# A change to a kernel

A Trainium2 kernel in Tile for eight cores. Each change is traced through the code before it is run; then its result is given, and at the end why.

## The inputs

From the reference program:

~~~python
kernel_name = 'mk_adaln_ffn_d1_seqx_r4_beae27'
~~~

The reference program's inputs, by name, type and shape, before any split over the cores:

~~~text
x: bfloat16 [8, 256, 512]
cond_2048: bfloat16 [8, 512]
L0_cond_W_emb: bfloat16 [512, 1024]
L0_cond_b_emb: bfloat16 [1024]
L0_cond_g_norm: bfloat16 [512]
L0_cond_W_qkv: bfloat16 [512, 1536]
L0_cond_g_q: bfloat16 [32]
L0_cond_g_k: bfloat16 [32]
L0_cond_W_out: bfloat16 [512, 512]
L0_ffn_norm_w: bfloat16 [512]
L0_ffn_gate_w: bfloat16 [32, 512]
L0_ffn_w13: bfloat16 [32, 512, 512]
L0_ffn_w2: bfloat16 [32, 256, 512]
L0_ffn_shared_gate_w: bfloat16 [512, 256]
L0_ffn_shared_up_w: bfloat16 [512, 256]
L0_ffn_shared_down_w: bfloat16 [256, 512]
~~~

## The kernel

This version passes the check below. Parts that the changes do not touch are left out, as marked.

~~~python
from concourse import bass, mybir
from concourse.masks import make_identity
from concourse.kernels.custom_comms.operand import get_peer_info
from concourse.libnrt import PhysicalAddress
from concourse.replica_groups import logical_to_physical_core_id
from concourse.kernels.custom_comms.mesh import tile_mesh_allgather_device
BF = mybir.dt.bfloat16
F32 = mybir.dt.float32
I32 = mybir.dt.int32
AF = mybir.ActivationFunctionType
OP = mybir.AluOpType
AX = mybir.AxisListType
GROUPS = [list(range(8))]
EPS = 1e-6
NE = 32
CAP = 512
NS = 9
BIG = 3.0e38
SAFE = 60.0
def input_shard_spec():
    b = ("core_a", "core_b", "hbm")
    return {"x": (b, None, None), "cond_2048": (b, None)}
def kernel(tc, ins, outs):
    nc = tc.nc
    out = outs[0]
    pid = nc.vector.partition_id()
    pe, act, dve, pool, sp = nc.tensor, nc.scalar, nc.vector, nc.gpsimd, nc.sync
    with tc.sbuf_pool(name="c", bufs=1) as c, tc.sbuf_pool(name="w", bufs=2) as w:
        vecs = c.tile([18, 128], BF, name="vecs")
        x_sb = c.tile([128, 2, 512], BF, name="x_sb")
# ... lines 31 to 37 stand in the diff
            sp.dma_start(out=vecs[16 + i:17 + i, :].rearrange("o (r d) -> o r d", r=4),
                          in_=ins[nm][:].unsqueeze(0).unsqueeze(0).to_broadcast([1, 4, 32]))
        vec2 = c.tile([4, 128], BF, name="vec2")
        pool.dma_start(out=vec2[:], in_=ins["L0_ffn_norm_w"][:].rearrange("(k p) -> k p", p=128))
        gw = c.tile([32, 512], BF, name="gw")
# ... lines 43 to 52 stand in the diff
        wshd = c.tile([128, 2, 512], BF, name="wshd")
        sp.dma_start(out=wshd[:], in_=ins["L0_ffn_shared_down_w"][:, :].rearrange("(k p) f -> p k f", p=128))
        epsc = c.tile([128, 1], F32, name="epsc")
        dve.memset(epsc[:], EPS)
        act.preload_act_table_set("natural_log_exp_and_others")
        ones = c.tile([128, 128], BF, name="ones")
# ... lines 59 to 71 stand in the diff
        iota = c.tile([128, 32], F32, name="iota")
        pool.iota(iota[:], [[1, 32]], base=0, channel_multiplier=0, allow_small_or_imprecise_dtypes=True)
        iotap = c.tile([128, 1], BF, name="iotap")
        pool.iota(iotap[:], [[0, 1]], base=0, channel_multiplier=1, allow_small_or_imprecise_dtypes=True)
        iotaq = c.tile([128, 1], BF, name="iotaq")
        pool.iota(iotaq[:], [[0, 1]], base=-32, channel_multiplier=1, allow_small_or_imprecise_dtypes=True)
        back = c.tile([128, 2], BF, name="back")
        pool.iota(back[:], [[-128, 2]], base=256, channel_multiplier=-1, allow_small_or_imprecise_dtypes=True)
        eo1 = c.tile([128, 4, 33], BF, name="eo1")
        pool.memset(eo1[:], 0.0)
        sus = [c.tile([128, 2, 257], BF, name=f"su{i}") for i in range(3)]
        for su in sus:
            dve.memset(su[:, :, 256:257], 0.0)
        ramp = c.tile([128, 16], F32, name="ramp")
        dve.memset(ramp[:, 0:8], 1.0 / 128)
        dve.memset(ramp[:, 8:16], 0.0)
        before = c.tile([128, 8], BF, name="before")
        dve.tensor_copy(out=before[:], in_=ramp[:, bass.ds(8 - pid, 8)])
        vau = c.tile([128, 2, 16, 33], BF, name="vau")
        dve.memset(vau[:, :, :, 32:33], 1.0)
        lg = c.tile([128, 2, 36], F32, name="lg")
        dve.memset(lg[:, :, 32:36], BIG)
        S = c.tile([128, 2, 32], BF, name="S")
# ... lines 95 to 102 stand in the diff
        cols = c.tile([128, 22], F32, name="cols")
        with tc.psum_pool(name="pa", bufs=2) as pa:
            def tq(shape=(128, 2, 256), dt=F32):
                return pa.tile(list(shape), dt, tag="pq", name="pq")
            def sm(shape, dt=F32):
                return pa.tile(list(shape), dt, tag="sm", name="sm")
            warm = pa.tile([128, 512], F32, tag="po", name="warm", bufs=1)
            wr = w.tile([128, 512], BF, name="wr", bufs=1)
            dve.memset(wr[:], 0.0)
            for i in range(9):
                pe.matmul(warm[:], ones[:], wr[:], start=True, stop=True)
            pv = sm((128, 18), BF)
            pe.transpose(pv[:], vecs[:], ident[0:18, 0:18])
# ... lines 116 to 126 stand in the diff
                scr = w.tile([128, 512], BF, name="scr")
# ... lines 128 to 134 stand in the diff
            pxts = []
            for k in range(4):
                if k % 2 == 0:
                    pxt = pa.tile([128, 2, 256], BF, tag="sc", name="pxt", bufs=3)
                    pxts.append(pxt)
                for t in range(2):
                    pe.transpose(pxt[:, k % 2, 128 * t:128 * t + 128], xn[:, t, 128 * k:128 * k + 128], ident[:])
            pss = sm((128, 8))
            for m in (4, 5, 6, 7, 0, 1, 2, 3):
                for k in range(4):
# ... lines 145 to 151 stand in the diff
            dve.scalar_tensor_tensor(out=gs[:], in0=ss[:, 0:4], scalar=1.0, in1=cols[:, 12:16], op0=OP.add, op1=OP.mult)
            xnT = c.tile([128, 4, 256], BF, name="xnT")
            for k in (0, 2, 1, 3):
                src = pxts[k // 2][:, k % 2, :]
                if k >= 2:
                    act.activation(out=xnT[:, k, :], in_=src, func=AF.Identity, scale=gs[:, k:k + 1], bias=ss[:, 4 + k:5 + k])
# ... lines 158 to 244 stand in the diff
            dve.tensor_mul(out=gn[:], in0=pg[:], in1=cols[:, 18:22].unsqueeze(2).to_broadcast([128, 4, 32]))
            gh = c.tile([128, 4, 2, 32], BF, name="gh")
# ... lines 247 to 275 stand in the diff
            dve.tensor_single_scalar(out=unsafe[:], in_=pun[:], scalar=0.0, op=OP.is_gt)
            flag = nc.values_load(unsafe[0:1, 0:1], min_val=0, max_val=1)
            with tc.If(flag > 0):
                mx = c.tile([128, 2, 16], F32, name="mx")
                for h in range(16):
                    hh = slice(32 * (h % 4), 32 * (h % 4) + 32)
                    pm = tq()
                    for t in range(2):
                        pe.matmul(pm[:, t, :], qkn[hh, h // 4, 0, 128 * t:128 * t + 128], qkn[hh, h // 4, 1, :],
                                  start=True, stop=True)
                    dve.reduce_max(out=mx[:, :, h:h + 1], in_=pm[:], axis=AX.X)
                mxr = c.tile([128, 2, 4, 32], BF, name="mxr")
                dve.memset(mxr[:], 0.0)
                for r in range(4):
                    dve.tensor_scalar_mul(out=mxr[:, :, r, 0:16], in0=mx[:], scalar1=-1.0)
                pmt = sm((128, 256), BF)
                for t in range(2):
                    pe.transpose(pmt[:, 128 * t:128 * t + 128], mxr[:, t, :, :].rearrange("p r h -> p (r h)"), ident[:])
# ... lines 294 to 300 stand in the diff
                return ps.tile(list(shape), dt, tag="mm", name="mm")
            psr = mm((128, 2, 32))
            for t in range(2):
                for k in range(4):
                    for z in range(2):
                        pe.matmul(psr[:, t, :], oT[:, k, 128 * t:128 * t + 128], mr[:, k, z, :],
                                  start=(k == 0 and z == 0), stop=(k == 3 and z == 1))
            pops = [mm((128, 2, 256)) for _ in range(2)]
            sq2 = c.tile([128, 4, 256], BF, name="sq2")
            def outproj(j):
                dst = pops[j // 2][:, j % 2, :]
                for k in range(4):
                    pe.matmul(dst, wout[:, k, 128 * j:128 * j + 128], oT[:, k, :], start=(k == 0), stop=False)
                pe.matmul(dst, ident[:], oT[:, j, :], start=False, stop=True)
# ... lines 315 to 321 stand in the diff
            for t in range(2):
                dve.max(out=m8[:, t, :], in_=lg[:, t, :])
            for t in range(2):
                dve.match_replace(out=lr[:, t, :], in_to_replace=m8[:, t, :], in_values=lg[:, t, :], imm_value=-BIG)
            mask = c.tile([128, 2, 32], BF, name="mask")
            dve.tensor_single_scalar(out=mask[:], in_=lr[:, :, 0:32], scalar=-BIG, op=OP.is_equal)
# ... lines 328 to 333 stand in the diff
            actv = c.tile([32, 1], BF, name="actv")
            dve.tensor_single_scalar(out=actv[:], in_=pcb[0:32, 32:33], scalar=0.0, op=OP.is_gt)
            actf = c.tile([32, 1], F32, name="actf")
            dve.tensor_copy(out=actf[:], in_=actv[:])
            cnt = c.tile([128, 32], BF, name="cnt")
            dve.tensor_copy(out=cnt[:], in_=pcb[:, 0:32])
            call = c.tile([128, 8, 32], BF, name="call")
            tile_mesh_allgather_device(tc, call[:], cnt[:], "R p f -> S p R f", replica_groups=GROUPS)
            act.activation(out=sq2[:, 2:4, :], in_=pops[1][:], func=AF.Square)
            pe.matmul(pcb[0:32, 34:35], tri[0:32, 0:32], actv[:], start=True, stop=True)
            dve.tensor_scalar(out=S[0:32, 0, :], in0=iota[0:32, :], scalar1=pcb[0:32, 34:35], scalar2=actf[:],
                              op0=OP.is_equal, op1=OP.mult)
            pe.matmul(pcb[0:1, 36:68], iotap[0:32, :], S[0:32, 0, :], start=True, stop=True)
            pe.matmul(pcb[0:1, 68:69], actv[:], ones[0:32, 0:1], start=True, stop=True)
            pe.matmul(pcb[0:1, 72:104], iotaq[0:32, :], S[0:32, 0, :], start=True, stop=True)
            eid = c.tile([1, 33], I32, name="eid")
            dve.tensor_copy(out=eid[:], in_=pcb[0:1, 36:69])
            eidw = c.tile([1, 32], I32, name="eidw")
            dve.tensor_scalar(out=eidw[:], in0=pcb[0:1, 72:104], scalar1=32.0, scalar2=None, op0=OP.add)
            ld = c.tile([128, 2, 32], F32, name="ld")
            dve.tensor_tensor(out=ld[:], in0=lg[:, :, 0:32], in1=m8[:, :, 4:5].to_broadcast([128, 2, 32]), op=OP.subtract)
            def loadw(eng, src, wp, tag, bufs, name):
                shape, nm = ([128, 4, 512], "L0_ffn_w13") if name == "w13" else ([128, 2, 512], "L0_ffn_w2")
                wt_ = wp.tile(shape, BF, name=name, tag=name + tag, bufs=bufs)
                ereg = src if not isinstance(src, bass.AP) else eng.value_load(src, min_val=0, max_val=NE - 1)
                eng.dma_start(out=wt_[:], in_=ins[nm][bass.ds(ereg, 1), :, :].rearrange("o (k p) f -> p (o k) f", p=128))
                return wt_
            w13s, w2s = [], []
            for j in range(NS):
# ... lines 363 to 385 stand in the diff
                    pe.matmul(ys[t][:], oT[:, k, 128 * t:128 * t + 128], wout[:, k, :], start=(k == 0), stop=False, skip_group_check=True)
            xo = c.tile([128, 2, 512], F32, name="xo")
            pool.tensor_add(out=xo[:], in0=x_sb[:], in1=o_tok[:])
            prk = mm((128, 2, 32))
            for t in range(2):
                if t:
                    pe.matmul(prk[:, 1, :], ones[:], mask[:, 0, :], start=True, stop=False)
                pe.matmul(prk[:, t, :], tri[:], mask[:, t, :], start=not t, stop=False)
                for r in range(8):
                    pe.matmul(prk[:, t, :], before[:, r:r + 1].to_broadcast([128, 128]), call[:, r, :], start=False, stop=(r == 7))
            ee = c.tile([128, 2, 32], F32, name="ee")
            for t in range(2):
                act.activation(out=ee[:, t, :], in_=ld[:, t, :], func=AF.Exp, scale=rht[:, t:t + 1])
            dum = c.tile([1, 2], F32, name="dum")
            act.activation(out=dum[:], in_=ee[0:1, :, 0], func=AF.Silu)
            em = c.tile([128, 2, 32], F32, name="em")
            dve.tensor_mul(out=em[:], in0=ee[:], in1=mask[:])
            den = c.tile([128, 2], F32, name="den")
            dve.reduce_sum(out=den[:], in_=em[:], axis=AX.X)
            rden = c.tile([128, 2, 1], F32, name="rden")
            dve.reciprocal(out=rden[:, :, 0], in_=den[:])
            wt = c.tile([128, 2, 32], F32, name="wt")
            dve.tensor_mul(out=wt[:], in0=em[:], in1=rden[:].to_broadcast([128, 2, 32]))
            dve.scalar_tensor_tensor(out=wkd[:, :, 0:32], in0=prk[:], scalar=float(CAP), in1=wt[:], op0=OP.is_lt, op1=OP.mult)
            dve.scalar_tensor_tensor(out=wkd[:, :, 32:64], in0=prk[:], scalar=float(CAP), in1=wt[:], op0=OP.is_ge, op1=OP.mult)
            star = c.tile([128, 2, 32], BF, name="star")
            dve.scalar_tensor_tensor(out=star[:], in0=prk[:], scalar=float(CAP - 1), in1=mask[:], op0=OP.is_equal, op1=OP.mult)
            def gu_mm(w13):
                pgg, pu = mm((128, 2, 256)), mm((128, 2, 256))
                for p, o in ((pgg, 0), (pu, 256)):
                    for i in range(2):
                        for k in range(4):
                            pe.matmul(p[:, i, :], w13[:, k, o + 128 * i:o + 128 * i + 128], hT[:, k, :], start=(k == 0), stop=(k == 3))
                sg = w.tile([128, 2, 256], F32, name="sg")
                act.activation(out=sg[:], in_=pgg[:], func=AF.Silu)
                return pu, sg
            def silu_up(w13, dst):
                pu, sg = gu_mm(w13)
                dve.tensor_mul(out=dst, in0=pu[:], in1=sg[:])
            a_sh = c.tile([128, 2, 256], BF, name="a_sh")
            pu_sh, sg_sh = gu_mm(wsh)
            pw = mm((128, 256), BF)
            for t in range(2):
                pe.transpose(pw[:, 128 * t:128 * t + 128], wkd[:, t, :], ident[:])
            pse = mm((32, 40))
            for t in range(2):
                pe.matmul(pse[:, 0:1], star[:, t, :], back[:, t:t + 1], start=(t == 0), stop=(t == 1))
            sidx = c.tile([32, 1], BF, name="sidx")
            dve.tensor_scalar(out=sidx[:], in0=pse[:, 0:1], scalar1=-1.0, scalar2=256.0, op0=OP.mult, op1=OP.add)
            wT = c.tile([128, 256], BF, name="wT")
            dve.tensor_copy(out=wT[:], in_=pw[:])
            pe.matmul(pse[0:1, 4:36], sidx[:], S[0:32, 0, :], start=True, stop=True)
            sid = c.tile([1, 32], I32, name="sid")
            dve.tensor_copy(out=sid[:], in_=pse[0:1, 4:36])
            dve.tensor_mul(out=a_sh[:], in0=pu_sh[:], in1=sg_sh[:])
            wds = c.tile([32, 256], BF, name="wds")
            dve.tensor_copy(out=wds[:], in_=wT[32:64, :])
            def weigh(n, js, a, asl):
                su = sus[n % 3]
                pwb = mm((128, 256))
                pe.matmul(pwb[:], S[:, 0, js].to_broadcast([128, 128]), wT[:], start=True, stop=True)
                dve.tensor_mul(out=a, in0=su[:, :, 0:256], in1=pwb[:].unsqueeze(1).to_broadcast([128, 2, 256]))
                sreg = pool.value_load(sid[0:1, js], min_val=0, max_val=256)
                pool.tensor_copy(out=asl, in_=su[:, :, bass.ds(sreg, 1)])
            def star_out(js, w2, asl, peo):
                for k in range(4):
                    for i in range(2):
                        pe.matmul(peo[:, k:k + 1], w2[:, i, 128 * k:128 * k + 128], asl[:, i, :], start=(i == 0), stop=(i == 1))
            def star_reg(js):
                return act.value_load(eidw[0:1, js], min_val=0, max_val=32)
            def star_put(ereg, peo):
                act.copy(out=eo1[:, :, bass.ds(ereg, 1)], in_=peo)
            nact = nc.values_load(eid[0:1, 32:33], min_val=0, max_val=NE)
            with tc.If(nact > NS):
                with tc.For_i(NS, nact, 1) as j:
                    w13 = loadw(sp, eid[0:1, bass.ds(j, 1)], w, "x", 2, "w13")
                    w2 = loadw(sp, eid[0:1, bass.ds(j, 1)], w, "x", 2, "w2")
                    a = w.tile([128, 2, 256], BF, name="ax")
                    asl = w.tile([128, 2, 1], BF, name="asl")
                    silu_up(w13, sus[2][:, :, 0:256])
                    weigh(2, bass.ds(j, 1), a[:], asl[:])
                    pex = mm((128, 4))
                    star_out(bass.ds(j, 1), w2, asl, pex)
                    star_put(star_reg(bass.ds(j, 1)), pex[:].unsqueeze(2))
# ... lines 470 to 477 left out
            for j in range(NS):
                if j == NS - 1:
                    peo = mm((128, EARLY, 4))
                    for i in range(EARLY):
                        star_out(slice(i, i + 1), w2s[i], asls[i], peo[:, i, :])
                silu_up(w13s[j], sus[j % 3][:, :, 0:256])
                if j == NS - 1:
                    for i in range(EARLY):
                        star_put(regs[i], peo[:, i, :].unsqueeze(2))
                weigh(j, slice(j, j + 1), acts[j][:], asls[j][:])
                regs.append(star_reg(slice(j, j + 1)))
            pairs = [(a_sh, wshd)] + [(acts[j], w2s[j]) for j in range(NS)]
            def down(q, lo, hi, c0=0, c1=256, stop=False):
                t, h = q // 2, slice(256 * (q % 2) + c0, 256 * (q % 2) + c1)
# ... lines 492 to 496 left out
            peo = mm((128, NS - EARLY, 4))
            for j in range(EARLY, NS):
                if j == NS - 1:
                    down(0, 0, 4)
                star_out(slice(j, j + 1), w2s[j], asls[j], peo[:, j - EARLY, :])
            for j in range(EARLY, NS):
                star_put(regs[j], peo[:, j - EARLY, :].unsqueeze(2))
# ... lines 504 to 510 left out
            peb = mm((32, 512), BF)
            for k in range(4):
                pe.transpose(peb[:, 128 * k:128 * k + 128], eoT[:, k, 0:32], ident[:])
# ... lines 514 to 519 left out
            yalls = [c.tile([128, 8, b - a], BF, name=f"yall{n}") for n, (t, a, b) in enumerate(pieces)]
            ybs = [c.tile([128, b - a], BF, name=f"yb{n}") for n, (t, a, b) in enumerate(pieces)]
            fix(0, slice(0, 256), True)
            fix(0, slice(256, 512), True)
            fix(1, slice(0, 512), False)
            for n, (t, a, b) in enumerate(pieces):
# ... lines 526 to 530 left out
            with tc.collective(replica_groups=GROUPS, shared_outs=[y[:] for y in yalls], sems=len(pieces)) as cc:
                for arm in tc.SwitchCoreId([mybir.EngineType.Pool, mybir.EngineType.SP]):
# ... lines 533 to 538 left out
                    for q, (t, a, b) in enumerate(pieces):
                        dst = out[:, 128 * t:128 * t + 128, a:b].rearrange("r p f -> p r f")
                        if rank == 0:
                            sp.dma_start(out=dst[:, 0, :], in_=ybs[q][:])
                            cc.wait_inc(cc.sems[q], sum(bin(m).count("1") for m in masks[1:]), acquire=[yalls[q][:]])
                            sp.dma_start(out=dst[:, 1:8, :], in_=yalls[q][:, 1:8, :])
# ... lines 545 to 547 left out
~~~

## The check

Each version is built for the chip and then run in the instruction-level simulator with its race detector on. The run must end, and the outputs must be finite and agree with the reference within bounds. A version can fail by a data race, a semaphore race, a deadlock, NaN or inf, wrong values, a read of memory that it has not written, or a refusal by the build. The simulator fills memory that was never written with NaN and refuses most reads of bytes that still belong to an earlier tile. Tile gives a tile its slot at its first write; tiles of one tag take their slots in the order in which the code first writes them, while other ready work may be reordered; a deadlock over slots is found when the kernel is built.

## Change 1, to the kernel above

~~~diff
--- before.py
+++ after.py
@@ -31,7 +31,8 @@
         sp.dma_start(out=x_sb[:], in_=ins["x"][0].rearrange("(c p) f -> p c f", p=128))
         act.dma_start(out=vecs[0:4, :], in_=ins["cond_2048"][0, :].rearrange("(k p) -> k p", p=128))
         wemb = c.tile([128, 4, 1024], BF, name="wemb")
-        sp.dma_start(out=wemb[:], in_=ins["L0_cond_W_emb"][:, :].rearrange("(k p) f -> p k f", p=128))
+        for o in (512, 0):
+            sp.dma_start(out=wemb[:, :, o:o + 512], in_=ins["L0_cond_W_emb"][:, o:o + 512].rearrange("(k p) f -> p k f", p=128))
         act.dma_start(out=vecs[4:12, :], in_=ins["L0_cond_b_emb"][:].rearrange("(k p) -> k p", p=128))
         act.dma_start(out=vecs[12:16, :], in_=ins["L0_cond_g_norm"][:].rearrange("(k p) -> k p", p=128))
         for i, nm in ((0, "L0_cond_g_q"), (1, "L0_cond_g_k")):
@@ -43,10 +44,11 @@
         pool.dma_start(out=gw[:], in_=ins["L0_ffn_gate_w"][:, :])
         wqkv = c.tile([128, 4, 3, 512], BF, name="wqkv")
         wq_src = ins["L0_cond_W_qkv"][:, :].rearrange("(k p) f -> p k f", p=128)
-        for i in range(3):
+        for i in range(2):
             sp.dma_start(out=wqkv[:, :, i, :], in_=wq_src[:, :, 512 * i:512 * i + 512])
         wout = c.tile([128, 4, 512], BF, name="wout")
         sp.dma_start(out=wout[:], in_=ins["L0_cond_W_out"][:, :].rearrange("(k p) f -> p k f", p=128))
+        sp.dma_start(out=wqkv[:, :, 2, :], in_=wq_src[:, :, 1024:1536])
         wsh = c.tile([128, 4, 512], BF, name="wsh")
         sp.dma_start(out=wsh[:, :, 0:256], in_=ins["L0_ffn_shared_gate_w"][:, :].rearrange("(k p) f -> p k f", p=128))
         sp.dma_start(out=wsh[:, :, 256:512], in_=ins["L0_ffn_shared_up_w"][:, :].rearrange("(k p) f -> p k f", p=128))
@@ -59,13 +61,13 @@
         dve.memset(ones[:], 1.0)
         ident = c.tile([128, 128], BF, name="ident")
         make_identity(nc, ident[:])
-        selw = c.tile([128, 144], BF, name="selw")
+        selw = c.tile([128, 28], BF, name="selw")
         dve.memset(selw[:], 0.0)
         for r in range(4):
-            dve.memset(selw[32 * r:32 * r + 32, 16 + r:17 + r], 1.0)
-        def sel(i, j):
-            o = 16 - 8 * i - 4 * j
-            return selw[:, o:o + 128]
+            dve.memset(selw[32 * r:32 * r + 32, 12 + r:13 + r], 1.0)
+        def sel(j, t):
+            o = 12 - 8 * j - 4 * t
+            return selw[:, o:o + 16]
         tri = c.tile([128, 128], BF, name="tri")
         pool.affine_select(out=tri[:], in_=ones[:], pattern=[[1, 128]], compare_op=OP.is_gt, fill=0.0,
                            base=0, channel_multiplier=-1)
@@ -95,8 +97,8 @@
         dve.memset(S[:], 0.0)
         wkd = c.tile([128, 2, 128], BF, name="wkd")
         dve.memset(wkd[:], 0.0)
-        def rsqrt(dst, src, tmp, scale):
-            act.activation(out=tmp, in_=src, func=AF.Ln, bias=epsc[:], scale=scale)
+        def rsqrt(dst, src, n, tmp):
+            act.activation(out=tmp, in_=src, func=AF.Ln, bias=epsc[0:src.shape[0], :], scale=1.0 / n)
             act.activation(out=dst, in_=tmp, func=AF.Exp, scale=-0.5)
         o_tok = c.tile([128, 2, 512], BF, name="o_tok")
         oT = c.tile([128, 4, 256], BF, name="oT")
@@ -116,11 +118,13 @@
             dve.tensor_copy(out=cols[:, 0:18], in_=pv[:])
             condT = c.tile([128, 4], BF, name="condT")
             dve.tensor_copy(out=condT[:], in_=pv[:, 0:4])
-            psb = sm((128, 2, 2, 128), BF)
-            selb = c.tile([128, 2, 2, 128], BF, name="selb")
-            for i in range(2):
-                for j in range(2):
-                    pe.transpose(psb[:, i, j, :], sel(i, j), ident[:])
+            gqk = c.tile([128, 1], F32, name="gqk")
+            dve.scalar_tensor_tensor(out=gqk[:], in0=cols[:, 16:17], scalar=1.0, in1=cols[:, 17:18], op0=OP.mult, op1=OP.mult)
+            psb = sm((16, 2, 2, 128), BF)
+            selb = c.tile([16, 2, 2, 128], BF, name="selb")
+            for j in range(2):
+                for t in range(2):
+                    pe.transpose(psb[:, j, t, :], sel(j, t), ident[:])
             dve.tensor_copy(out=selb[:], in_=psb[:])
             ssq = c.tile([128, 2], F32, name="ssq")
             for t in range(2):
@@ -128,7 +132,7 @@
                 act.activation(out=scr[:], in_=x_sb[:, t, :], func=AF.Square, accum_out=ssq[:, t:t + 1])
             rx = c.tile([128, 2], F32, name="rx")
             lx = c.tile([128, 2], F32, name="lx")
-            rsqrt(rx[:], ssq[:], lx[:], 1.0 / 512)
+            rsqrt(rx[:], ssq[:], 512, lx[:])
             xn = c.tile([128, 2, 512], BF, name="xn")
             for t in range(2):
                 dve.tensor_scalar_mul(out=xn[:, t, :], in0=x_sb[:, t, :], scalar1=rx[:, t:t + 1])
@@ -145,7 +149,7 @@
                     pe.matmul(pss[:, m:m + 1], wemb[:, k, 128 * m:128 * m + 128], condT[:, k:k + 1],
                               start=(k == 0), stop=(k == 3))
             for i in range(6):
-                pe.matmul(warm[:], ones[:], selb[:].rearrange("p i j q -> p (i j q)"), start=True, stop=True)
+                pe.matmul(warm[:], ones[:], xn[:, 0, :], start=True, stop=True)
             ss = c.tile([128, 8], F32, name="ss")
             dve.tensor_add(out=ss[:], in0=pss[:], in1=cols[:, 4:12])
             gs = c.tile([128, 4], F32, name="gs")
@@ -158,87 +162,10 @@
                 else:
                     dve.tensor_scalar(out=xnT[:, k, :], in0=src, scalar1=gs[:, k:k + 1], scalar2=ss[:, 4 + k:5 + k],
                                       op0=OP.mult, op1=OP.add)
-            qkn = c.tile([128, 4, 2, 256], BF, name="qkn")
-            def qk(ms):
-                raws, pr = [], sm((128, 256))
-                for i, m in enumerate(ms):
-                    pq = tq()
-                    for j in range(2):
-                        for k in (0, 2, 1, 3):
-                            pe.matmul(pq[:, j, :], wqkv[:, k, j, 128 * m:128 * m + 128], xnT[:, k, :],
-                                      start=(k == 0), stop=(k == 3))
-                    sq = w.tile([128, 2, 256], BF, name="sq")
-                    raw = w.tile([128, 2, 256], BF, name="raw")
-                    dve.tensor_copy(out=raw[:], in_=pq[:])
-                    act.activation(out=sq[:], in_=pq[:], func=AF.Square)
-                    for j in range(2):
-                        pe.matmul(pr[:], sel(i, j), sq[:, j, :], start=(i == 0 and j == 0), stop=(i == len(ms) - 1 and j == 1))
-                    raws.append(raw)
-                lq = w.tile([128, 256], F32, name="lq")
-                r8 = w.tile([128, 256], BF, name="r8")
-                rsqrt(r8[:], pr[:], lq[:], 1.0 / 32)
-                for i, m in enumerate(ms):
-                    pb = sm((128, 2, 256))
-                    for j in range(2):
-                        pe.matmul(pb[:, j, :], selb[:, i, j, :], r8[:], start=True, stop=True)
-                    for j in range(2):
-                        dve.scalar_tensor_tensor(out=qkn[:, m, j, :], in0=pb[:, j, :], scalar=cols[:, 16 + j:17 + j],
-                                                 in1=raws[i][:, j, :], op0=OP.mult, op1=OP.mult)
-            def vt(t):
-                pvv = pa.tile([128, 512], F32, tag="sc", name="pvv", bufs=3)
-                for k in range(4):
-                    pe.matmul(pvv[:], xnT[:, k, 128 * t:128 * t + 128], wqkv[:, k, 2, :], start=(k == 0), stop=(k == 3))
-                vsrc = pvv[:].rearrange("p (h d) -> p h d", h=16)
-                if t:
-                    act.copy(out=vau[:, t, :, 0:32], in_=vsrc)
-                else:
-                    dve.tensor_copy(out=vau[:, t, :, 0:32], in_=vsrc)
-            def scores(m, guard):
-                es = []
-                for r in range(4):
-                    h = slice(32 * r, 32 * r + 32)
-                    hh = 32 * r + 4 * m + r
-                    psc = pa.tile([128, 2, 256], F32, tag="sc", name="psc", bufs=3)
-                    if guard:
-                        pe.matmul(psc[:], ident[h, hh:hh + 1].to_broadcast([32, 128]),
-                                  negT[h, :].unsqueeze(1).to_broadcast([32, 2, 256]), start=True, stop=False)
-                    for t in range(2):
-                        pe.matmul(psc[:, t, :], qkn[h, m, 1, 128 * t:128 * t + 128], qkn[h, m, 0, :],
-                                  start=not guard, stop=True)
-                    e = w.tile([128, 2, 256], BF, name="e", tag=f"e{r}")
-                    act.activation(out=e[:], in_=psc[:], func=AF.Exp, scale=32.0 ** -0.5)
-                    es.append(e)
-                return es
-            def av(m, es):
-                po = pa.tile([128, 2, 4, 33], F32, tag="po", name="po", bufs=1)
-                for q in range(2):
-                    for r in range(4):
-                        for t in range(2):
-                            pe.matmul(po[:, q, r, :], es[r][:, t, 128 * q:128 * q + 128], vau[:, t, 4 * m + r, :],
-                                      start=(t == 0), stop=(t == 1))
-                rec = w.tile([128, 2, 4, 1], F32, name="rec")
-                dve.reciprocal(out=rec[:], in_=po[:, :, :, 32:33])
-                for q in range(2):
-                    dve.tensor_mul(out=o_tok[:, q, 128 * m:128 * m + 128].rearrange("p (r d) -> p r d", r=4),
-                                   in0=po[:, q, :, 0:32], in1=rec[:, q, :, :].to_broadcast([128, 4, 32]))
-                pt = sm((128, 256), BF)
-                for q in range(2):
-                    pe.transpose(pt[:, 128 * q:128 * q + 128], o_tok[:, q, 128 * m:128 * m + 128], ident[:])
-                dve.tensor_copy(out=oT[:, m, :], in_=pt[:])
-            qk((0, 1))
-            qk((2, 3))
-            es0 = scores(0, False)
-            vt(0)
-            vt(1)
-            es1 = scores(1, False)
-            av(0, es0)
-            es0 = scores(2, False)
-            av(1, es1)
-            es1 = scores(3, False)
-            pv2 = tq((128, 4), BF)
+            pv2 = sm((128, 4), BF)
             pe.transpose(pv2[:], vec2[:], ident[0:4, 0:4])
             dve.tensor_copy(out=cols[:, 18:22], in_=pv2[:])
-            pg = tq((128, 4, 32), BF)
+            pg = sm((128, 4, 32), BF)
             for k in range(4):
                 pe.transpose(pg[:, k, :], gw[:, 128 * k:128 * k + 128], ident[0:32, 0:32])
             gn = c.tile([128, 4, 32], F32, name="gn")
@@ -247,29 +174,150 @@
             dve.tensor_copy(out=gh[:, :, 0, :], in_=gn[:])
             dve.tensor_tensor(out=gh[:, :, 1, :], in0=gn[:], in1=gh[:, :, 0, :], op=OP.subtract)
             woT = c.tile([128, 4, 512], BF, name="woT")
-            for j in range(4):
-                pwt = tq((128, 512), BF)
-                for k in range(4):
-                    pe.transpose(pwt[:, 128 * k:128 * k + 128], wout[:, k, 128 * j:128 * j + 128], ident[:])
-                dve.tensor_copy(out=woT[:, j, :], in_=pwt[:])
-            pM = tq((128, 4, 32))
-            for k in range(4):
-                for j in range(4):
-                    for z in range(2):
-                        pe.matmul(pM[:, k, :], woT[:, j, 128 * k:128 * k + 128], gh[:, j, z, :],
-                                  start=(j == 0 and z == 0), stop=(j == 3 and z == 1))
-            mf = c.tile([128, 4, 32], F32, name="mf")
-            dve.tensor_add(out=mf[:], in0=pM[:], in1=gn[:])
             mr = c.tile([128, 4, 2, 32], BF, name="mr")
-            dve.tensor_copy(out=mr[:, :, 0, :], in_=mf[:])
-            dve.tensor_tensor(out=mr[:, :, 1, :], in0=mf[:], in1=mr[:, :, 0, :], op=OP.subtract)
-            av(2, es0)
-            av(3, es1)
-            gp = c.tile([128, 2], F32, name="gp")
-            dve.tensor_mul(out=gp[:, 0:1], in0=cols[:, 16:17], in1=cols[:, 17:18])
-            dve.tensor_mul(out=gp[:, 1:2], in0=gp[:, 0:1], in1=gp[:, 0:1])
+            def wo_t(jj):
+                pwt = tq((128, 2, 512), BF)
+                for j in range(2):
+                    for k in range(4):
+                        pe.transpose(pwt[:, j, 128 * k:128 * k + 128], wout[:, k, 128 * (2 * jj + j):128 * (2 * jj + j) + 128], ident[:])
+                act.copy(out=woT[:, 2 * jj:2 * jj + 2, :], in_=pwt[:])
+            def router_m():
+                pM = tq((128, 4, 32))
+                for k in range(4):
+                    for j in range(4):
+                        for z in range(2):
+                            pe.matmul(pM[:, k, :], woT[:, j, 128 * k:128 * k + 128], gh[:, j, z, :],
+                                      start=(j == 0 and z == 0), stop=(j == 3 and z == 1))
+                mf = c.tile([128, 4, 32], F32, name="mf")
+                dve.tensor_add(out=mf[:], in0=pM[:], in1=gn[:])
+                dve.tensor_copy(out=mr[:, :, 0, :], in_=mf[:])
+                dve.tensor_tensor(out=mr[:, :, 1, :], in0=mf[:], in1=mr[:, :, 0, :], op=OP.subtract)
+            qkn = c.tile([128, 4, 2, 256], BF, name="qkn")
+            raws = [c.tile([128, 2, 256], BF, name=f"raw{m}") for m in range(4)]
+            sqs = [c.tile([128, 2, 256], BF, name=f"sq{m}") for m in range(4)]
+            def qk(m, j, tag="pq"):
+                pq = pa.tile([128, 256], F32, tag=tag, name="pqh", bufs=3 if tag == "sc" else 2)
+                for k in (0, 2, 1, 3):
+                    pe.matmul(pq[:], wqkv[:, k, j, 128 * m:128 * m + 128], xnT[:, k, :], start=(k == 0), stop=(k == 3))
+                act.activation(out=sqs[m][:, j, :], in_=pq[:], func=AF.Square)
+                return pq
+            def raw(m, j, pq):
+                dve.tensor_copy(out=raws[m][:, j, :], in_=pq[:])
+            def norm(m):
+                ph = sm((16, 128))
+                for j in range(2):
+                    for t in range(2):
+                        pe.matmul(ph[:], sel(j, t), sqs[m][:, j, 128 * t:128 * t + 128], start=(j == 0 and t == 0), stop=(j == 1 and t == 1))
+                lr_ = w.tile([16, 128], F32, name="lr_")
+                rr = w.tile([16, 128], BF, name="rr")
+                rsqrt(rr[:], ph[:], 32, lr_[:])
+                return rr
+            def norm2(m, rr):
+                for j in range(2):
+                    pb = sm((128, 256))
+                    for t in range(2):
+                        pe.matmul(pb[:, 128 * t:128 * t + 128], selb[:, j, t, :], rr[:], start=True, stop=True)
+                    if j == 0:
+                        dve.scalar_tensor_tensor(out=qkn[:, m, 0, :], in0=pb[:], scalar=gqk[:], in1=raws[m][:, 0, :],
+                                                 op0=OP.mult, op1=OP.mult)
+                    else:
+                        dve.tensor_mul(out=qkn[:, m, 1, :], in0=pb[:], in1=raws[m][:, 1, :])
+            def vt(t):
+                pvv = tq((128, 512))
+                for k in range(4):
+                    pe.matmul(pvv[:], xnT[:, k, 128 * t:128 * t + 128], wqkv[:, k, 2, :], start=(k == 0), stop=(k == 3))
+                vsrc = pvv[:].rearrange("p (h d) -> p h d", h=16)
+                if t:
+                    act.copy(out=vau[:, t, :, 0:32], in_=vsrc)
+                else:
+                    dve.tensor_copy(out=vau[:, t, :, 0:32], in_=vsrc)
+            es = {}
+            def score(m, r, guard=False):
+                h = slice(32 * r, 32 * r + 32)
+                hh = 32 * r + 4 * m + r
+                psc = pa.tile([128, 2, 256], F32, tag="sc", name="psc", bufs=3)
+                if guard:
+                    pe.matmul(psc[:], ident[h, hh:hh + 1].to_broadcast([32, 128]),
+                              negT[h, :].unsqueeze(1).to_broadcast([32, 2, 256]), start=True, stop=False)
+                for t in range(2):
+                    pe.matmul(psc[:, t, :], qkn[h, m, 1, 128 * t:128 * t + 128], qkn[h, m, 0, :],
+                              start=not guard, stop=True)
+                e = w.tile([128, 2, 256], BF, name="e", tag=f"e{r}", bufs=4)
+                act.activation(out=e[:], in_=psc[:], func=AF.Exp, scale=32.0 ** -0.5)
+                es[m, r] = e
+            def av(m):
+                po = pa.tile([128, 2, 4, 33], F32, tag="po", name="po", bufs=1)
+                for q in range(2):
+                    for r in range(4):
+                        for t in range(2):
+                            pe.matmul(po[:, q, r, :], es[m, r][:, t, 128 * q:128 * q + 128], vau[:, t, 4 * m + r, :],
+                                      start=(t == 0), stop=(t == 1))
+                rec = w.tile([128, 2, 4, 1], F32, name="rec")
+                dve.reciprocal(out=rec[:], in_=po[:, :, :, 32:33])
+                for q in range(2):
+                    dve.tensor_mul(out=o_tok[:, q, 128 * m:128 * m + 128].rearrange("p (r d) -> p r d", r=4),
+                                   in0=po[:, q, :, 0:32], in1=rec[:, q, :, :].to_broadcast([128, 4, 32]))
+            def av_t(m):
+                pt = sm((128, 256), BF)
+                for q in range(2):
+                    pe.transpose(pt[:, 128 * q:128 * q + 128], o_tok[:, q, 128 * m:128 * m + 128], ident[:])
+                dve.tensor_copy(out=oT[:, m, :], in_=pt[:])
+            with tc.manual_schedule(engines={mybir.EngineType.PE, mybir.EngineType.DVE, mybir.EngineType.Activation}):
+                q0 = qk(0, 0)
+                raw(0, 0, q0)
+                k0 = qk(0, 1)
+                raw(0, 1, k0)
+                q1 = qk(1, 0, "sc")
+                raw(1, 0, q1)
+                r0 = norm(0)
+                k1 = qk(1, 1, "sc")
+                norm2(0, r0)
+                wo_t(0)
+                raw(1, 1, k1)
+                r1 = norm(1)
+                for r in range(3):
+                    score(0, r)
+                norm2(1, r1)
+                wo_t(1)
+                q2 = qk(2, 0)
+                raw(2, 0, q2)
+                score(0, 3)
+                k2 = qk(2, 1)
+                raw(2, 1, k2)
+                score(1, 0)
+                score(1, 1)
+                r2 = norm(2)
+                vt(0)
+                norm2(2, r2)
+                score(1, 2)
+                score(1, 3)
+                vt(1)
+                q3 = qk(3, 0)
+                raw(3, 0, q3)
+                score(2, 0)
+                score(2, 1)
+                k3 = qk(3, 1)
+                raw(3, 1, k3)
+                r3 = norm(3)
+                av(0)
+                score(2, 2)
+                norm2(3, r3)
+                score(2, 3)
+                router_m()
+                av_t(0)
+                av(1)
+                for r in range(3):
+                    score(3, r)
+                av_t(1)
+                av(2)
+                score(3, 3)
+                av_t(2)
+                av(3)
+                av_t(3)
+            gp = c.tile([128, 1], F32, name="gp")
+            dve.tensor_mul(out=gp[:], in0=gqk[:], in1=gqk[:])
             gm = c.tile([128, 1], BF, name="gm")
-            dve.tensor_single_scalar(out=gm[:], in_=gp[:, 1:2], scalar=SAFE * SAFE / 32.0, op=OP.is_gt)
+            dve.tensor_single_scalar(out=gm[:], in_=gp[:], scalar=SAFE * SAFE / 32.0, op=OP.is_gt)
             pun = sm((1, 1))
             pe.matmul(pun[:], gm[:], ones[:, 0:1], start=True, stop=True)
             unsafe = c.tile([1, 1], I32, name="unsafe")
@@ -294,7 +342,10 @@
                 negT = c.tile([128, 256], BF, name="negT")
                 dve.tensor_copy(out=negT[:], in_=pmt[:])
                 for m in range(4):
-                    av(m, scores(m, True))
+                    for r in range(4):
+                        score(m, r, True)
+                    av(m)
+                    av_t(m)
         with tc.psum_pool(name="ps", bufs=6, reuse_waits="tile") as ps, tc.psum_pool(name="py", bufs=1, reuse_waits="tile") as py, \
                 tc.manual_schedule(engines={mybir.EngineType.PE, mybir.EngineType.DVE, mybir.EngineType.Activation}):
             def mm(shape=(128, 512), dt=F32):
@@ -315,7 +366,6 @@
             outproj(0)
             outproj(1)
             act.activation(out=sq2[:, 0:2, :], in_=pops[0][:], func=AF.Square)
-            outproj(2)
             dve.tensor_copy(out=lg[:, :, 0:32], in_=psr[:])
             m8 = c.tile([128, 2, 8], F32, name="m8")
             lr = c.tile([128, 2, 36], F32, name="lr")
@@ -328,6 +378,7 @@
             pcb = mm((128, 112))
             for t in range(2):
                 pe.matmul(pcb[0:32, 32:33], mask[:, t, :], ones[:, 0:1], start=(t == 0), stop=(t == 1))
+            outproj(2)
             for t in range(2):
                 pe.matmul(pcb[:, 0:32], ones[:], mask[:, t, :], start=(t == 0), stop=(t == 1))
             outproj(3)
@@ -363,23 +414,24 @@
                 w13s.append(loadw(sp, eid[0:1, j:j + 1], c, str(j), 1, "w13"))
             for j in range(NS):
                 w2s.append(loadw(sp, eid[0:1, j:j + 1], c, str(j), 1, "w2"))
-            pss2 = mm((128, 256))
-            for k in range(4):
-                pe.matmul(pss2[:], ones[:], sq2[:, k, :], start=(k == 0), stop=(k == 3))
             pst = mm((128, 2))
             for t in range(2):
                 for k in range(4):
                     pe.matmul(pst[:, t:t + 1], sq2[:, k, 128 * t:128 * t + 128], ones[:, 0:1], start=(k == 0), stop=(k == 3))
+            rht = c.tile([128, 2], F32, name="rht")
+            rhtb = c.tile([128, 2], BF, name="rhtb")
+            lht = c.tile([128, 2], F32, name="lht")
+            rsqrt(rhtb[:], pst[:], 512, lht[:])
+            act.activation(out=rht[:], in_=lht[:], func=AF.Exp, scale=-0.5)
+            prh = mm((128, 256))
+            for t in range(2):
+                pe.matmul(prh[:, 128 * t:128 * t + 128], rhtb[:, t:t + 1].to_broadcast([128, 128]), ident[:], start=True, stop=True)
             rhb = c.tile([128, 256], BF, name="rhb")
-            lh = c.tile([128, 256], F32, name="lh")
-            rsqrt(rhb[:], pss2[:], lh[:], 1.0 / 512)
+            act.copy(out=rhb[:], in_=prh[:])
             hT = c.tile([128, 4, 256], BF, name="hT")
             for j in range(4):
                 dve.scalar_tensor_tensor(out=hT[:, j, :], in0=pops[j // 2][:, j % 2, :], scalar=cols[:, 18 + j:19 + j],
                                          in1=rhb[:], op0=OP.mult, op1=OP.mult)
-            rht = c.tile([128, 2], F32, name="rht")
-            lht = c.tile([128, 2], F32, name="lht")
-            rsqrt(rht[:], pst[:], lht[:], 1.0 / 512)
             ys = [py.tile([128, 512], F32, name=f"y{t}") for t in range(2)]
             for t in range(2):
                 for k in range(4):
~~~

### Trace

1. Hunks in order.
 - `wemb` loads as two column halves.
 - The V part of `wqkv` loads after `wout`.
 - `selw` becomes [128, 28] and `sel(j, t)` a 16-column window.
 - `rsqrt` takes `n` and slices `epsc`.
 - New `gqk`; `psb` and `selb` have 16 partitions.
 - The warm matmuls read `xn`.
 - `pv2` and `pg` move to tag `sm`, ahead of attention.
 - `qk`, `norm`, `norm2`, `wo_t`, `router_m`, `score`, `av` and `av_t` are split and run in a manual schedule over PSUM tags `pq`, `sm`, `sc` and `po`; `e{r}` has 4 buffers.
 - `gp` is one column, and the guarded branch calls the new helpers.
 - `outproj(2)` moves behind the first `pcb` group.
 - `pss2` disappears; `rhtb`, `prh` and an ACT copy produce `rhb`.

2. `wemb`: the offsets 512 and 0 with width 512 cover columns 0 to 1023. The `pss` loop starts at m=4 (column 512) and ends at m=3 (columns 384 to 511), so each byte read is written. `wqkv` parts 0 and 1 come from the loop and part 2 from `1024:1536`; `vt` reads part 2. Tile supplies the waits.

3. Does any `sel` window leave `selw` or collide with another? The ones sit at column 12+r.
 - (j,t)=(0,0): o=12, window 12:28, index r.
 - (0,1): o=8, index 4+r.
 - (1,0): o=4, index 8+r.
 - (1,1): o=0, window 0:16, index 12+r.
 The last column is 27 of 28. Rows 8j+4t+r fill 0 to 15 once each.

4. `pe.transpose(psb[:, j, t, :], sel(j, t), ident[:])` turns [128,16] into [16,128], the declared shape; all of `psb` is 4*128*2 = 1024 bytes. In `norm`, `ph` [16,128] receives four matmuls in one group, start at (0,0), stop at (1,1). Each adds zeros to the rows of the others. Row 8j+4t+r ends as the sum of squares of head r in token half t.

5. `rsqrt(rr[:], ph[:], 32, lr_[:])` slices the bias to `epsc[0:16, :]`, matching 16 partitions. The scale 1/32 is the old one. In the other calls the source has 128 partitions and n=512, again the old scale.

6. `norm2`: lhsT `selb[:, j, t, :]` [16,128], rhs `rr` [16,128]. Partition 32r+d picks row 8j+4t+r, columns are tokens within half t. The two halves write columns 0:128 and 128:256, each with start. The Trainium skill (PSUM page) says a start clears bits over the bank but not data; neither half accumulates afterwards, so the first remains intact. Both DVE instructions take one PSUM tensor, `pb`, and one SBUF tensor, which the same page allows.

7. Is the gain still right? q is multiplied by `gqk` = g_q*g_k, and k by no gain. The dot product over d contains g_q*g_k once, as before. `gp = gqk*gqk` equals the former second column, so the safety test compares the same quantity. The guarded maxima use the same `qkn` products.

8. PSUM space: `pq` 2, `sm` 2, `sc` 3, `po` 1 make 8 banks. `pwt` is 2*512*2 = 2048 bytes, exactly one bank; each transpose writes 128 even-count bf16 columns. The ACT copy reads it legally. `pM` is 512 bytes.

9. Can the fixed order hang on a slot?
 - Tag `pq`, two slots: q0, k0, pwt0 (waits for raw(0,0), traced earlier), pwt1 (raw(0,1), earlier), q2 (copy of pwt0), k2 (copy of pwt1), vt(0) (raw(2,0)), vt(1) (raw(2,1)), q3, k3, pM (raw(3,0)). All releases are traced before the request.
 - Tag `sc`, three slots: the two `pxt` tiles are read by `xnT` before the block. q1, k1 and psc(0,0) follow; psc(0,1) needs raw(1,0), and psc(0,2) needs raw(1,1), both above. Each later psc needs only an older Exp.
 - Tag `sm`, two slots: each `ph`, `pb`, `pt` is read inside its helper.
 - Tag `po`: `warm` has no reader; av(1) waits for the DVE multiplies of av(0), traced before it.
 No wait points forward in the trace.

10. Data order inside the block: score(0,*) follows norm2(0), score(1,*) norm2(1), score(2,*) norm2(2), score(3,*) norm2(3). vt(0) and vt(1) precede av(0). router_m follows wo_t(0), wo_t(1) and the early `gh`. score(2,3) and score(3,3) precede av(2) and av(3). Each `o_tok` slice is written by av(m) before av_t(m). With four `e{r}` buffers, m=0 to 3 all fit.

11. ACT and DVE both read the `pq` or `sc` bank in `qk` and `raw`. Would that collide? Square is traced first, then the copy; Tile serialises two engines on one bank. Row-tile matmuls at different r use different `psc` tiles, and a reused slot comes after an ACT read, so no two row tiles write a bank together.

12. Guarded branch: `score(m, r, True)` puts `negT` in with start and adds both halves without start, same row tile. `negT` is written before the loop. Row 32r+4m+r matches the layout of `mxr`. `es[m, r]` is fresh for each m.

13. `outproj(2)`: `pops[1]` is now first written after `pcb`. Tag `mm` holds psr, pops[0], pcb, pops[1], pst, prh: six of six. `prk` then needs psr, whose reader `lg` lies far above. The mask matmul waits on DVE work needing only `psr`, so no cycle. `sq2[:, 2:4]` is still squared after `outproj(3)`.

14. `prh`: the stationary operand is `rhtb` broadcast along columns, the moving one `ident`; out[m,n] = rhtb[n], per token, the layout that `rhb` had. `rhtb` is bf16 as `rhb` was; `rht` remains F32 from `lht`. PE follows the Exp and the ACT copy follows PE; `hT` comes next. No bf16 sum is added.

15. Warm matmuls: `xn[:, 0, :]` is [128,512] and written earlier. SBUF growth is 8 KiB for `e`, about 4 KiB for raws and sqs, less the old `lq` and `r8`; small.

16. No fault found. The riskiest access is the reuse of `sc` by k1 and the scores with `raw(1, 1, k1)` delayed past `wo_t(0)`; it closes because that line stands ahead of the first `score(0, r)`. A pass is forecast, the remaining risk lying in numeric tolerance and builder behaviour around the manual block.

Verdict before the run: it passes the check (chance of passing: 83 in 100).

### Result

The version passed the check.

## Why change 1 passed

A near version deadlocked:

~~~text
concourse.bass_interp.DeadlockException: Deadlock detected!
Tile e_478 (needed by I-479, InstActivation from kernel.py::246) is waiting for a slot of tag 'e0' of pool 'w' (bufs=2); all of that tag's slots are held by e_370, e_422.
If the tiles on a line above must be live at the same time, raise bufs= for their tag or give some of them another tag.
Core 0, ins I-484, InstActivation from kernel.py::246 deadlocked waiting for instruction I-479, InstActivation from kernel.py::246 to start in instruction I-484
Core 0, ins I-490, InstActivation from kernel.py::202 deadlocked waiting for instruction I-484, InstActivation from kernel.py::246 to start in instruction I-490
[cut]
~~~

From that version to this one:

~~~diff
--- before.py
+++ after.py
@@ -243,5 +243,5 @@
                     pe.matmul(psc[:, t, :], qkn[h, m, 1, 128 * t:128 * t + 128], qkn[h, m, 0, :],
                               start=not guard, stop=True)
-                e = w.tile([128, 2, 256], BF, name="e", tag=f"e{r}")
+                e = w.tile([128, 2, 256], BF, name="e", tag=f"e{r}", bufs=4)
                 act.activation(out=e[:], in_=psc[:], func=AF.Exp, scale=32.0 ** -0.5)
                 es[m, r] = e
~~~

The place most likely to break is the Exp output `e`. Its tag `e{r}` now carries `bufs=4`; pool `w` otherwise gives 2. The manual schedule fixes the order on PE, DVE and ACT. Before `av(0)` it traces `score(0, 0)`, `score(1, 0)` and `score(2, 0)`, so tag `e0` has three live tiles, and `e1` likewise. `e2` and `e3` reach only two, because `score(2, 2)` and `score(2, 3)` come after `av(0)`.

With `bufs=2` the message says `e_478` waits for a slot of `e0` held by `e_370` and `e_422`. The readers that free `e_370` are the matmuls of `av(0)`. On PE these stand behind `norm(3)`, whose `ph` matmuls need the Square of `qk(3, 1)`. ACT runs that Square after the Exps of `score(2, 0)` and `score(2, 1)`, which closes the cycle. The message chain fits: I-479, I-484 behind it, then I-490, likely that Square.

The removed code also had two slots, but traced `scores(2, False)` after `av(0, es0)`, so two were enough.

The rule, from the message and the code: in a fixed engine order, a tag needs as many slots as it has tiles live at once before the oldest one's last reader can run. Three are needed here and four are given. A count of three was not run.

On a chip. No chip run of this version is shown, and a pass in the simulator leaves that open.

The trace in hindsight. The forecast was right. The deciding line is in step 10: "With four `e{r}` buffers, m=0 to 3 all fit." It holds, but it does not work out how many tiles are live before `av(0)` (three for `e0` and `e1`), nor what two slots would do. Step 9 runs only the PSUM tags. Step 16 calls the reuse of `sc` the riskiest access; the near run broke at tag `e0` instead, while the `sc` order in step 9 recounts correctly. The pass settles, for the simulator, the open doubts of step 16 about tolerance and the builder around the manual block. The guarded branch of step 12 is not shown to have run.

To carry over. When a change fixes the engine order and moves producers ahead of consumers, count for every tag, SBUF tags included, the tiles live at once before the oldest tile's last reader. Compare that peak with `bufs`, and check what that reader's engine must finish first.
